# Four-layer graph network: edge gathers, segment scans, attention and node updates

A Trainium2 kernel in raw Bass, and a series of changes to it. Each change is traced through the code, then its result is given.

Edges are processed in NCH chunks, RING chunks per loop turn, in each of four layers. For every chunk the pool gathers the first columns of `rows` from `h_table` by indirect DMA, and the remaining `PE_COLS` columns come from TensorE. For those, layer 0 compares keys with `target` into `bit_hots`, the scalar engine casts them to `one_hots` and stores them in `hots`, and later layers reload them through `loaded_hots`; matmuls write the tiles to PSUM banks and `pick` moves them into `rows`. The vector engine forms messages, sums them by segment with a scan over `keeps`, and transposes them into `outs` for storing, after which a node phase gathers the sums and updates h. Separate semaphores count loads, casts, tiles, picks and stores, and buffer rotations wait on semaphore counts of this kind.

## The inputs

The reference program's inputs, by name, type and shape:

~~~text
x: float32 [12500, 32]
src: int32 [400000]
dst: int32 [400000]
edge_attr_3: float32 [400000, 3]
edge_attr_32: float32 [400000, 32]
edge_attr_5: float32 [400000, 5]
edge_weight1: float32 [400000, 1]
L1_gnn_Wq: float32 [32, 32]
L1_gnn_Wk: float32 [32, 32]
L1_gnn_Wv: float32 [32, 32]
L1_gnn_Wo: float32 [32, 32]
L2_gnn_W: float32 [32, 32]
L3_gnn_W: float32 [6, 8, 8]
~~~

## The kernel

This version passes the check below. Parts that the changes do not touch are left out, as marked.

~~~python
from contextlib import ExitStack
import math
import numpy as np
import concourse.bass as bass
from concourse import mybir
F32 = mybir.dt.float32
I32 = mybir.dt.int32
I16 = mybir.dt.int16
BF16 = mybir.dt.bfloat16
F32R = mybir.dt.float32r
ALU = mybir.AluOpType
ACT = mybir.ActivationFunctionType
AX_X = mybir.AxisListType.X
P = 128
D = 32
G = 4
J = 25
CH = D * J
RING = 5
LAYERS = 4
PT = 14
SH = 9
SINGLE, DIAG = 7, 3
COEFS = SINGLE + DIAG
PRODUCTS = 7
BIG = 1.0e30
FAR = -(2.0 ** 100)
H0 = 14
PE_COLS = ((8, 8, 8, 7, 8), (6, 6, 6, 6, 6), (7, 7, 7, 7, 8), (5, 5, 5, 4, 5))
PE_MAX = max(max(c) for c in PE_COLS)
BIT_BUFS = (3, 3, 4, 4)
LOOK = (3, 3, 4, 4)
TILE_BUFS = (3, 2, 4, 2)
TILE_BANKS = ((4, 5, 7), (4, 5), (2, 3, 4, 5), (4, 5))
LN_EPS = 1.0e-5
Z_EPS = 1.0e-6
START = 1
H0_BUF = (0, 1, 0, 1, 2)
SPANS = (slice(0, 512), slice(512, CH))
SINGLE_ROWS, SH_ROWS = 3 * G * SINGLE, 3 * G * COEFS
SPREAD_START = PRODUCTS * (RING - 1) + START
TILE_AFTER = (0, 2, 4, 5)
M_COL, Z_COL = D, D + D // 2
LAYER3_TERMS = [(0, 0), (0, 1), (1, 2), (1, 3), (2, 2), (2, 5), (3, 2), (3, 5), (4, 5), (5, 4), (6, 4)]
def gnn_kernel(nc, x_in, src_c, src_pe, dst_c, dst_p, dst_blocks, pattern_c, sh_c, wq, wk, wv, wo, w2, w3,
               c_ones, c_tri, c_group, c_iota, c_half, c_diag, c_sel, c_expand, c_mz, c_coupling, c_target, c_shift, out):
    KT = x_in.shape[1]
    NCH = src_c.shape[0]
    TURNS = NCH // RING
    PIECES = KT // PT
    N_PAD = KT * P
    GE = NCH * CH
    E = G * GE
    PC = PT * D
    H1 = KT // H0
    KEYS = PE_MAX * (NCH + 2)
    assert NCH % RING == 0 and KT % PT == 0 and all(sum(PE_COLS[l]) % b[l] == 0 for l in range(LAYERS) for b in (TILE_BUFS, BIT_BUFS))
    assert all(sum(PE_COLS[l]) % LOOK[l] == 0 and all(n <= m for n, m in zip(PE_COLS[l], PE_COLS[0])) for l in range(LAYERS))
    assert LOOK[0] == TILE_BUFS[0] and all(LOOK[l] == BIT_BUFS[l] for l in range(1, LAYERS))
    h_table = nc.dram_tensor("h_table", [N_PAD, D], F32, kind="Internal").ap()
    q_table = nc.dram_tensor("q_table", [N_PAD, D], F32, kind="Internal").ap()
    q_edges = nc.dram_tensor("q_edges", [E + N_PAD, D], F32, kind="Internal").ap()
    key_rows = nc.dram_tensor("key_rows", [NCH + 2, PE_MAX * P], I16, kind="Internal").ap()
    h0_rows = nc.dram_tensor("h0_rows", [NCH + 2, PE_MAX * P], I16, kind="Internal").ap()
    hots = nc.dram_tensor("hots", [NCH + 3, PE_MAX, P, H1 * P], BF16, kind="Internal").ap()
    keep_flat = nc.dram_tensor("keep_flat", [E], F32, kind="Internal").ap()
    keep_rows = keep_flat.rearrange("(g c k) -> c g k", g=G, c=NCH)
    sh_split = nc.dram_tensor("sh_split", [NCH, 3, G * SINGLE * CH], BF16, kind="Internal").ap()
    diag_split = nc.dram_tensor("diag_split", [NCH, 3, G * DIAG * CH], BF16, kind="Internal").ap()
    sums = nc.dram_tensor("sums", [E, D], F32, kind="Internal").ap()
    attn = nc.dram_tensor("attn", [E, 2 * D], F32, kind="Internal").ap()
# ... lines 72 to 74 left out
    with ExitStack() as ctx:
        def sb(name, shape, dt=F32):
            return ctx.enter_context(nc.sbuf_tensor(name, shape, dt))
        def sem(name):
            return ctx.enter_context(nc.semaphore(name))
        def sems(name, n=RING):
            return [sem(f"{name}{r}") for r in range(n)]
# ... lines 82 to 92 left out
        rows = sb("rows", [P, RING, CH])
        edge_in = sb("edge_in", [P, RING, CH])
        keep_in = sb("keep_in", [P, RING, CH])
        keeps = [keep_in[:, r, :] for r in range(RING)]
        outs = sb("outs", [P, RING, 2 * CH])
        node_rows = outs[:, :, :].rearrange("p r c -> p (r c)")
        h_parts = sb("h_parts", [P, 2, KT * D], F32R)
        keys = sb("keys", [P, RING, PE_MAX * P], I16)
        h0_of = sb("h0_of", [P, KEYS], I16)
        h0_mask = sb("h0_mask", [P, PE_MAX, H0])
        tile_rows = sb("tile_rows", [P, H0 * D])
        target = sb("target", [P, H1, 2], I16)
        one_hots = [sb(f"one_hot{b}", [P, H1, P], F32R) for b in range(max(TILE_BUFS))]
        bit_hots = [sb(f"bit_hot{b}", [P, H1, P], BF16)[:, :, :] for b in range(2)]
        loaded_hots = [keys[:, b, 0:H1 * P].bitcast(BF16).rearrange("p (h n) -> p h n", n=P) for b in range(4)]
        work = sb("work", [P, 14, CH])
        (hT, qT, keep, qh, prod, u, d, Z, ph, O, mz_m, mz, nb, s_sb) = (work[:, k, :] for k in range(14))
        one_hot_lo = work[:, 5:7, :].rearrange("p a c -> p (a c)").bitcast(BF16).rearrange("p (j n) -> p j n", n=P)
        one_hot_hi = work[:, 7:9, :].rearrange("p a c -> p (a c)").bitcast(BF16)[:, 0:J * KT]\
            .rearrange("p (j n) -> p j n", n=KT)
        node_work = work[:, 10:14, :].rearrange("p a c -> p (a c)")[:, 0:6 * PC].rearrange("p (a c) -> p a c", c=PC)
        h_new, nT, nt = node_work[:, 0:2, :], node_work[:, 2:4, :], node_work[:, 4:6, :]
        mx = sb("mx", [P, CH + 1])
        sh_parts = u[:, :].bitcast(BF16)[:, 0:3 * J * COEFS].rearrange("p (k e) -> p k e", k=3)
        sh_rest = d[:, 0:J * COEFS]
        shT = [row[0:SH_ROWS, h * (CH // 2):(h + 1) * (CH // 2)].bitcast(BF16) for row in (u, d, Z) for h in range(2)][0:RING]
        weighted = [qT, qh, prod, ph]
        nb_wide = work[:, 12:14, :].rearrange("p a c -> p (a c)")[:, 0:CH + 1]
        mz_parts = qh[:, 0:3 * P].rearrange("p (a m) -> p a m", m=P)
        h0_keys = [work[0:H0, k, h * 400:h * 400 + PE_COLS[1][0] * P // 2].bitcast(I16) for k, h in ((1, 0), (1, 1), (2, 0))]
        h0_hots = [work[:, k, h * 400:h * 400 + PE_COLS[1][0] * P // 2].bitcast(BF16) for k, h in ((8, 0), (8, 1), (9, 0))]
        far = work[:, 9, 400:400 + H0 * D // 2].bitcast(BF16)
        bit_hots.append(nb[:, 0:H1 * P // 2].bitcast(BF16).rearrange("p (h n) -> p h n", n=P))
        spare = work[:, 13, 6 * PC - 3 * CH:CH]
        samples = spare[:, 0:RING * J].bitcast(I32)
        dst_parts = spare[:, RING * J:RING * J + 2 * J].bitcast(I32).rearrange("p (a j) -> p a j", j=J)
        dst_pairs = spare[:, RING * J + 2 * J:RING * J + 4 * J].bitcast(I16).rearrange("p (a j b) -> p a j b", j=J, b=2)
        part_mean = prod[:, KT:5 * KT].rearrange("p (a k) -> p a k", k=KT)
        part_bias = hT[:, 0:4 * KT].rearrange("p (a k) -> p a k", k=KT)
        ones, tri, shift, corner = (mx[:, k * P:(k + 1) * P] for k in range(4))
        in_block = work[:, 5:9, :].rearrange("p a c -> p (a c)")[:, 0:KT * J].rearrange("p (k j) -> p k j", j=J)
        blocks = in_block.bitcast(I32)
        node_id, end = work[:, 9, 0:KT], work[:, 2, 0:KT]
        node_id_int = work[:, 9, KT:2 * KT].bitcast(I32)
        group_ones = sb("group_ones", [P, P])
        iota = sb("iota", [P, P], I16)
        half = sb("half", [P, 3])
        sel = sb("sel", [P, PRODUCTS, P], BF16)
        diag_of = sb("diag_of", [P, 2, J * DIAG])
        staged = [0]
        def stage(parts, *shape):
            n = int(np.prod(shape))
            at, staged[0] = staged[0], staged[0] + n
            flat = node_rows[0:parts, at:at + n]
            return flat if len(shape) == 1 else flat.rearrange("p (a b) -> p a b", b=shape[1])
# ... lines 148 to 169 left out
        psum = ctx.enter_context(nc.psum_tensor("psum", [P, 8 * 512], F32))
# ... lines 171 to 189 left out
        outs_ready, outs_stored = sems("outs_ready"), sems("outs_stored")
        one_hot_ready, counts_ready, counts_added = sem("one_hot_ready"), sem("counts_ready"), sem("counts_added")
        window_loaded, keep_made, keep_stored = sem("window_loaded"), sem("keep_made"), sem("keep_stored")
        prod_ready, score_ready, z_ready, mz_made, mz_loaded, nb_ready = sem("prod_ready"), sem("score_ready"), sem("z_ready"), sem("mz_made"), sem("mz_loaded"), sem("nb_ready")
        decay_in, decay_ready, p_in, p_ready = sem("decay_in"), sem("decay_ready"), sem("p_in"), sem("p_ready")
        mx_ready, rise_ready = sem("mx_ready"), sem("rise_ready")
        sh_made, sh_stored, shT_loaded = sem("sh_made"), sem("sh_stored"), sems("shT_loaded")
        bcast_ready, weighted_ready, weighted_used = sem("bcast_ready"), sem("weighted_ready"), sem("weighted_used")
        msg_scanned = sem("msg_scanned")
        mask_made = sem("mask_made")
        step = sem("step")
        h_ready, h_stored = sem("h_ready"), sems("h_stored", 2)
        q_ready, q_stored, q_scattered = sem("q_ready"), sem("q_stored"), sem("q_scattered")
        first_loaded, first_gathered, first_stored = sem("first_loaded"), sem("first_gathered"), sem("first_stored")
        node_index_ready, node_gathered = sem("node_index_ready"), sems("node_gathered", PIECES)
        border_loaded = sem("border_loaded")
        prep_lhs, prep_ps = sem("prep_lhs"), sem("prep_ps")
        var_ready, std_ready = sem("var_ready"), sem("std_ready")
        part_in, part_exp = sem("part_in"), sem("part_exp")
        mix_in, mix_ps, mix_out = sem("mix_in"), sem("mix_ps"), sem("mix_out")
        x_ready, x_stored = sem("x_ready"), sem("x_stored")
        block = ctx.enter_context(nc.Block())
        def use(l, t, more=0):
            return t + (l * TURNS + 1 + more)
        def gathers(l, t, r, more=0):
            each = 16 * (J - PE_COLS[l][r])
            return t * each + (each * (1 + more) + (16 * TURNS * (J - PE_COLS[l - 2][r]) if l >= 2 else 0))
        per_turn = [sum(c) for c in PE_COLS]
        tile_base = [sum(TURNS * per_turn[k] + PE_COLS[k][0] for k in range(l)) for l in range(LAYERS + 1)]
        def first_tile(l, chunk):
            return chunk // RING * per_turn[l] + sum(PE_COLS[l][0:chunk % RING])
        def tiles(l, chunk, which):
            return [first_tile(l, chunk) + q for q in which if q < PE_COLS[l][chunk % RING]]
        def place(l, i):
            chunk = max(c for c in range(3 * RING) if first_tile(l, c) <= i)
            return chunk, i - first_tile(l, chunk)
        one_hot_base = [tile_base[l] + sum(LOOK[0:l]) for l in range(LAYERS + 1)]
        def hots_of(l, t, i):
            chunk, q = place(l, i)
            c = bass.ds(chunk if t is None else t * RING + chunk, 1)
            return hots[c, PE_MAX - PE_COLS[l][chunk % RING] + q, :, :].rearrange("o p n -> (o p) n")
        def stores_of(t, i):
            n = i // BIT_BUFS[0] + 1
            return (n if t is None else t * (per_turn[0] // BIT_BUFS[0]) + n) * 16
        def loads_before(l, b):
            return sum(TURNS * per_turn[k] // BIT_BUFS[k] + (PE_COLS[k][0] + 3 * BIT_BUFS[k] - 2 - b) // BIT_BUFS[k]
                       for k in range(1, l) if b < BIT_BUFS[k])
        def loads_of(l, t, i):
            n = loads_before(l, i % BIT_BUFS[l]) + i // BIT_BUFS[l] + 1
            return (n if t is None else t * (per_turn[l] // BIT_BUFS[l]) + n) * 16
        def tile_no(base, l, t, i):
            return base[l] + i if t is None else t * per_turn[l] + (base[l] + i)
        def keys_use(l, t, chunk):
            n = l * (TURNS + (1 if chunk % RING < 2 else 0)) + chunk // RING + 1
            return n if t is None else t + n
        def h0_use(t, chunk):
            r = chunk % RING
            b = H0_BUF[r]
            n = chunk // RING * H0_BUF.count(b) + H0_BUF[0:r + 1].count(b)
            return b, n if t is None else t * H0_BUF.count(b) + n
        def h0_made(t, chunk):
            return chunk + 1 + START if t is None else t * RING + (chunk + 1 + START)
        def h0_before(t, chunk):
            r = chunk % RING
            back = min(k for k in range(1, RING + 1) if H0_BUF[r - k] == H0_BUF[r])
            return chunk - back + 1 + START if t is None else t * RING + (chunk - back + 1 + START)
        def chunk_no(l, t, r, more=0):
            return t * RING + (l * NCH + r + 1 + more)
        @block.sync
        def _(sp):
# ... lines 260 to 277 left out
            def store_h(n):
                q = n % PIECES
                sp.wait_ge(h_ready, n + 1)
                sp.dma_start(h_table[q * PT * P:(q + 1) * PT * P, :].rearrange("(k p) f -> p k f", p=P),
                             h_new[:, n % 2, :].rearrange("p (k f) -> p k f", f=D)).then_inc(h_stored[n % 2], 16)
# ... lines 283 to 285 left out
            sp.dma_start(key_rows.rearrange("c k -> (c k)").rearrange("(p n) -> p n", p=P), key_i16).then_inc(keys_stored, 16)
            sp.dma_start(h0_rows.rearrange("c k -> (c k)").rearrange("(p n) -> p n", p=P), h0_i16).then_inc(h0_stored, 16)
            def load_keys(l, t, chunk):
                n = PE_COLS[l][chunk % RING] * P
                c = bass.ds(chunk if t is None else t * RING + chunk, 1)
                sp.dma_start(keys[:, chunk % RING, 0:n], key_rows[c, PE_MAX * P - n:PE_MAX * P].broadcast_to([P, n]))\
                    .then_inc(keys_loaded[chunk % RING], 16)
            for l in range(LAYERS):
# ... lines 294 to 303 left out
                with sp.Fori(0, TURNS) as t:
                    for r in range(RING):
# ... lines 306 to 309 left out
                        for g in range(G):
                            sp.dma_start(keeps[r][D * g:D * g + D, :],
                                         keep_rows[c, g, :].broadcast_to([D, CH])).then_inc(keep_loaded[r], 16)
                        if l == 0:
                            sp.wait_ge(edge_used[r], t + START)
# ... lines 315 to 327 left out
                        if l == 0:
                            sp.wait_ge(one_hot_made, tile_no(one_hot_base, l, t, first_tile(l, max(r - 2, 0)) + START))
                            load_keys(l, t, r + 2)
                for r in range(RING):
                    sp.wait_ge(outs_stored[r], 16 * (l + 1) * TURNS + START)
                if l == 1:
                    last = attn_chunks[NCH - 1:NCH, D - 1:3 * D:D, (J - 1) * 2 * D:J * 2 * D]
                    sp.dma_start(border[:, :, :], last.broadcast_to([P, 3, 2 * D])).then_inc(border_loaded, 16)
                else:
                    last = sums_chunks[NCH - 1:NCH, D - 1:3 * D:D, (J - 1) * D:J * D]
                    sp.dma_start(border[:, :, 0:D], last.broadcast_to([P, 3, D])).then_inc(border_loaded, 16)
                for q in range(PIECES):
                    if l < LAYERS - 1:
                        store_h((l + 1) * PIECES + q)
                    if l == 0:
                        sp.wait_ge(q_ready, q + 1)
                        sp.dma_start(q_table[q * PT * P:(q + 1) * PT * P, :].rearrange("(k p) f -> p k f", p=P),
                                     node_rows[:, q * PC:(q + 1) * PC].rearrange("p (k f) -> p k f", f=D)).then_inc(q_stored, 16)
                    if l == LAYERS - 1:
                        sp.wait_ge(x_ready, q + 1)
                        sp.dma_start(out[:, q * PT:(q + 1) * PT, :], xs[:, q * PT:(q + 1) * PT, :]).then_inc(x_stored, 16)
            sp.wait_ge(x_stored, 16 * PIECES)
        @block.gpsimd
        def _(pool):
            for l in range(LAYERS):
                if l == 0:
                    pool.wait_ge(keep_made, 1)
                if l == 1:
                    pool.wait_ge(q_zeroed, 16 * TURNS)
                    for q in range(PIECES):
                        pool.wait_ge(q_ready, q + 1)
                        for k in range(q * PT, (q + 1) * PT):
                            nc.gpsimd.indirect_dma_start(
                                out=q_edges[:, :], out_offset=bass.IndirectOffsetOnAxis(ap=begin_row[:, k:k + 1], axis=0),
                                in_=node_rows[:, k * D:(k + 1) * D], in_offset=None).then_inc(q_scattered, 16)
                    pool.wait_ge(first_loaded, 16)
                    pool.wait_ge(q_stored, 16 * PIECES)
                    nc.gpsimd.indirect_dma_start(
                        out=first_q[:, :], out_offset=None, in_=q_table[:, :],
                        in_offset=bass.IndirectOffsetOnAxis(ap=first_idx[:, :], axis=0)).then_inc(first_gathered, 16)
                    pool.wait_ge(first_gathered, 16)
                    pool.wait_ge(q_scattered, 16 * KT)
                    pool.dma_start(q_chunks[0, 0:P:D, 0:D], first_q[:, :]).then_inc(first_stored, 16)
                for a in range(2):
                    pool.wait_ge(h_stored[a], 16 * ((PIECES * (l + 1) + 1 - a) // 2))
                pool.wait_ge(parts_ready, PIECES * (l + 1))
                with pool.Fori(0, TURNS) as t:
                    for r in range(RING):
                        pool.wait_ge(rows_used[r], use(l, t, START - 1))
                        pool.wait_ge(idx_loaded[r], use(l, t) * 16)
                        pool.sem_inc(chunk_begun, 1)
                        for j in range(J - PE_COLS[l][r]):
                            nc.gpsimd.indirect_dma_start(
                                out=rows[:, r, j * D:(j + 1) * D], out_offset=None, in_=h_table[:, :],
                                in_offset=bass.IndirectOffsetOnAxis(ap=idx[:, r, j:j + 1], axis=0)).then_inc(rows_gathered[l % 2][r], 16)
                if l == 0:
                    pool.wait_ge(block_ready, 1)
                    for k in range(KT):
                        nc.gpsimd.indirect_dma_start(
                            out=blocks[:, k, :], out_offset=None, in_=dst_blocks[:, :],
                            in_offset=bass.IndirectOffsetOnAxis(ap=end_row[:, k:k + 1], axis=0)).then_inc(block_gathered, 16)
                    pool.wait_ge(node_index_ready, 1)
                for r in range(RING):
                    pool.wait_ge(outs_stored[r], 16 * (l + 1) * TURNS + START)
                table, width = (attn, 2 * D) if l == 1 else (sums, D)
                for k in range(KT):
                    nc.gpsimd.indirect_dma_start(
                        out=node_rows[:, k * width:(k + 1) * width], out_offset=None, in_=table[:, :],
                        in_offset=bass.IndirectOffsetOnAxis(ap=end_row[:, k:k + 1], axis=0)).then_inc(node_gathered[k // PT], 16)
        @block.scalar
        def _(act):
            for s in (*outs_stored, msg_scanned, sh_stored):
                act.sem_inc(s, START)
            def std(n):
                act.wait_ge(var_ready, n + 1)
                nc.scalar.activation(ln[:, 2, :], ln[:, 1, :], ACT.Sqrt, bias=eps[:, :], scale=1.0 / D).then_inc(std_ready, 1)
            def mix_copy(n, scale):
                act.wait_ge(mix_ps, n + 1)
                nc.scalar.activation(nT[:, 1, :], node_ps[:, 0:PC], ACT.Copy, scale=scale).then_inc(mix_out, 1)
            def store(l, t, r, chunks, width):
                act.wait_ge(outs_ready[r], use(l, t))
                act.dma_start(chunks[bass.ds(t * RING + r, 1)].rearrange("o p c -> (o p) c"),
                              outs[:, r, 0:width]).then_inc(outs_stored[r], 16)
            def cast_one_hot(l, t, i):
                if l == 0:
                    act.wait_ge(one_hot_made, tile_no(one_hot_base, l, t, i + 1 + START))
                    nc.scalar.activation(one_hots[i % LOOK[l]][:, :, :], bit_hots[i % BIT_BUFS[l]], ACT.Copy).then_inc(one_hot_cast, 1)
                    act.dma_start(hots_of(l, t, i), bit_hots[i % BIT_BUFS[l]].rearrange("p h n -> p (h n)"))\
                        .then_inc(hot_stored[i % BIT_BUFS[l]], 16)
                else:
                    act.wait_ge(hot_loaded[i % BIT_BUFS[l]], loads_of(l, t, i))
                    if t is not None or i >= LOOK[l]:
                        act.wait_ge(tile_ready, tile_no(tile_base, l, t, i + 1 - LOOK[l]))
                    nc.scalar.activation(one_hots[i % LOOK[l]][:, :, :], loaded_hots[i % BIT_BUFS[l]], ACT.Copy).then_inc(one_hot_cast, 1)
                    if t is not None or i > 0:
                        act.wait_ge(one_hot_cast, tile_no(one_hot_base, l, t, i))
                        load_hot(l, t, i + BIT_BUFS[l] - 1)
            def load_hot(l, t, i):
                b = i % BIT_BUFS[l]
                act.dma_start(loaded_hots[b].rearrange("p h n -> p (h n)"), hots_of(l, t, i)).then_inc(hot_loaded[b], 16)
            def load_first(l):
                if l == 1:
                    for b in range(BIT_BUFS[0]):
                        act.wait_ge(hot_stored[b], 16 * ((one_hot_base[1] + BIT_BUFS[0] - 1 - b) // BIT_BUFS[0]))
                    act.wait_ge(one_hot_made, one_hot_base[1] + START)
                else:
# ... lines 434 to 438 left out
            def cast_first(l):
                if l > 0:
                    act.wait_ge(parts_ready, PIECES * (l + 1))
                for i in range(PE_COLS[l][0] + LOOK[l]):
                    cast_one_hot(l, None, i)
            def cast_next(l, t, r, which):
                for i in tiles(l, r + 1, which):
                    cast_one_hot(l, t, i + LOOK[l])
# ... lines 447 to 449 left out
            for c in range(NCH + 1, NCH + 3):
                act.dma_start(hots[c].rearrange("k p n -> p k n"),
                              qT.bitcast(BF16)[:, 0:H1 * P].unsqueeze(1).broadcast_to([P, PE_MAX, H1 * P])).then_inc(hots_zeroed, 16)
            act.wait_ge(keep_made, 1)
            act.dma_start(keep_flat.rearrange("(p n) -> p n", p=P), keep_all).then_inc(keep_stored, 16)
            cast_first(0)
            act.wait_ge(hots_zeroed, 32)
            with act.Fori(0, TURNS) as t:
                act.dma_start(q_edges[bass.ds(t * (RING * P * J), RING * P * J), :].rearrange("(p r a) f -> p r (a f)", p=P, r=RING),
                              qT.unsqueeze(1).broadcast_to([P, RING, CH])).then_inc(q_zeroed, 16)
                for r in range(RING):
                    cast_next(0, t, r, range(PE_MAX))
                    store(0, t, r, sums_chunks, CH)
            load_first(1)
            for q in range(PIECES):
                std(PIECES + q)
                mix_copy(q, float(D) ** -0.5)
            def load_h0(t, chunk):
                b, _ = h0_use(t, chunk)
                c = bass.ds(chunk if t is None else t * RING + chunk, 1)
                n = PE_COLS[1][chunk % RING] * P
                act.dma_start(h0_keys[b], h0_rows[c, PE_MAX * P - n:PE_MAX * P].broadcast_to([H0, n])).then_inc(h0_loaded[b], 16)
            act.wait_ge(parts_ready, PIECES * 2)
            act.wait_ge(h0_stored, 16)
            act.wait_ge(q_zeroed, 16 * TURNS)
            for chunk in range(2):
                load_h0(None, chunk)
            cast_first(1)
            with act.Fori(0, TURNS) as t:
                for r in range(RING):
                    n = chunk_no(0, t, r)
                    act.wait_ge(h0_hot_made, h0_before(t, r + 2))
                    load_h0(t, r + 2)
                    act.wait_ge(keep_loaded[r], use(1, t) * (16 * G))
# ... lines 484 to 520 left out
        def _(pe):
# ... lines 522 to 527 left out
            def tile_at(base, l, c, i, each):
                return base[l] + i if c is None else c * each + (base[l] + i)
            def gather_tile(l, c, i, each=None):
                b, hot = i % TILE_BUFS[l], i % LOOK[l]
                pe.wait_ge(one_hot_cast, tile_at(one_hot_base, l, c, i + 1, each or PE_COLS[l][0]))
                if c is not None or i >= TILE_BUFS[l]:
                    pe.wait_ge(tile_used, tile_at(tile_base, l, c, i + 1 - TILE_BUFS[l], each or PE_COLS[l][0]))
                if l == 1:
                    chunk, q = place(l, i)
                    if q == 0:
                        pe.wait_ge(h0_hot_made, h0_made(c, chunk))
                    nc.tensor.matmul(banks[TILE_BANKS[l][b]][:, 0:H0 * D], h0_hots[H0_BUF[chunk % RING]][:, q * P:(q + 1) * P],
                                     far, start=True, stop=False)
# ... lines 541 to 546 left out
            def gather_first(l):
                pe.wait_ge(parts_ready, PIECES * (l + 1))
                for i in range(PE_COLS[l][0]):
                    gather_tile(l, None, i)
# ... lines 551 to 568 left out
            def mix(n, weight):
                pe.wait_ge(mix_in, n + 1)
                nc.tensor.matmul(node_ps[:, 0:PC], weight[:, :], nT[:, 0, :], start=True, stop=True).then_inc(mix_ps, 1)
# ... lines 572 to 600 left out
            def spread(t, r, n):
                pe.wait_ge(weighted_ready, t * (RING * PRODUCTS) + (r * PRODUCTS + max(n - 1, 0) + START))
                if n == 0:
                    pe.wait_ge(shT_loaded[r], t * 32 + 32)
                for cols in SPANS:
                    last = nc.tensor.matmul(bcast[n % 2][:, cols], sel[0:SH_ROWS, n, :], shT[r][:, cols], start=True, stop=True)
                last.then_inc(bcast_ready, 1)
# ... lines 608 to 629 left out
        def _(v):
# ... lines 631 to 633 left out
            def link(ins):
                steps[0] += 1
                ins.then_inc(step, 1)
                v.wait_ge(step, steps[0])
            def by_edge(ap):
                return ap.rearrange("p (i j) -> p j i", j=J)
            def pairs(ap):
                return ap.rearrange("p a (n b) -> p a n b", b=2)
            def spread_over(ap, n):
                return ap.unsqueeze(2).broadcast_to([P, ap.shape[1], n])
# ... lines 644 to 650 left out
            def parts_of(q):
                return [h_parts[:, k, q * PC:(q + 1) * PC].rearrange("p (f k) -> p k f", f=D) for k in range(2)]
            def layer_norm(n, q):
# ... lines 654 to 666 left out
                nc.vector.scalar_tensor_tensor(out=h.rearrange("p (k f) -> p k f", f=D), in0=xc, scalar=0.0,
                                               in1=spread_over(ln[:, 3, :], D), op0=ALU.max, op1=ALU.mult).then_inc(h_ready, 1)
                v.wait_ge(h_ready, n + 1)
                high, low = parts_of(q)
# ... lines 671 to 692 left out
            link(nc.vector.tensor_copy(samples, dst_window[:, J:E // P + 1:J]))
            nc.vector.tensor_tensor(keep_all, dst_window[:, 1:E // P + 1], dst_window[:, 0:E // P], ALU.is_equal).then_inc(keep_made, 1)
            v.wait_ge(keep_made, 1)
            def make_one_hot(l, t, i):
                chunk, q = place(l, i)
                v.wait_ge(keys_loaded[chunk % RING], keys_use(l, t, chunk) * 16)
                by_pair = [P, H1, P // 2, 2]
                if t is not None or i >= BIT_BUFS[l]:
                    v.wait_ge(one_hot_cast, tile_no(one_hot_base, l, t, i + 1 - BIT_BUFS[l]))
                    v.wait_ge(hot_stored[i % BIT_BUFS[l]], stores_of(t, i - BIT_BUFS[l]))
                nc.vector.tensor_tensor(pairs(bit_hots[i % BIT_BUFS[l]]),
                                        pairs(keys[:, chunk % RING, q * P:(q + 1) * P].unsqueeze(1)).broadcast_to(by_pair),
                                        target[:, :, :].unsqueeze(2).broadcast_to(by_pair), ALU.is_equal).then_inc(one_hot_made, 1)
            def mask_h0(l, t, chunk):
                n = PE_COLS[l][chunk % RING]
                at = chunk * PE_MAX + PE_MAX - n
                of = h0_of[:, bass.ds(at if t is None else t * (RING * PE_MAX) + at, n)]
                nc.vector.tensor_tensor(h0_mask[:, 0:n, :], of.unsqueeze(2).broadcast_to([P, n, H0]),
                                        iota[:, 0:H0].unsqueeze(1).broadcast_to([P, n, H0]), ALU.is_equal).then_inc(mask_made, 1)
            def make_h0_hot(t, chunk):
                b, n = h0_use(t, chunk)
                v.wait_ge(h0_loaded[b], n * 16)
                nc.vector.tensor_scalar(h0_hots[b][0:H0, :], h0_keys[b], half[0:H0, 2:3], None, ALU.is_equal).then_inc(h0_hot_made, 1)
            def pick(l, t, i):
                (chunk, q), b = place(l, i), i % TILE_BUFS[l]
                if l == 1:
                    v.wait_ge(tile_ready, tile_no(tile_base, l, t, i + 1))
                    j = J - PE_COLS[l][chunk % RING] + q
                    nc.vector.reduce_max(rows[:, chunk % RING, j * D:(j + 1) * D],
                                         banks[TILE_BANKS[l][b]][:, 0:H0 * D].rearrange("p (f h) -> p f h", f=D),
                                         axis=AX_X).then_inc(tile_used, 1)
                    v.wait_ge(tile_used, tile_no(tile_base, l, t, i + 1))
                    v.sem_inc(picked, 1)
                    return
                if q == 0:
                    mask_h0(l, t, chunk)
                    v.wait_ge(mask_made, (t * RING if t is not None else 0) + (max(l - 1, 0) * (NCH + 1) + chunk + 1))
                v.wait_ge(tile_ready, tile_no(tile_base, l, t, i + 1))
                if t is not None or tile_base[l] + i > 0:
                    v.wait_ge(picked, tile_no(tile_base, l, t, i))
                nc.vector.tensor_tensor(tile_rows[:, :].rearrange("p (f h) -> p f h", f=D),
                                        banks[TILE_BANKS[l][b]][:, 0:H0 * D].rearrange("p (f h) -> p f h", f=D),
                                        h0_mask[:, q:q + 1, :].broadcast_to([P, D, H0]), ALU.mult).then_inc(tile_used, 1)
                if l == 0:
                    make_one_hot(l, t, i + TILE_BUFS[l])
                v.wait_ge(tile_used, tile_no(tile_base, l, t, i + 1))
                j = J - PE_COLS[l][chunk % RING] + q
                nc.vector.reduce_sum(rows[:, chunk % RING, j * D:(j + 1) * D], tile_rows[:, :].rearrange("p (f h) -> p f h", f=D),
                                     axis=AX_X).then_inc(picked, 1)
            def pick_first(l):
                if l == 0:
                    for i in range(TILE_BUFS[l]):
                        make_one_hot(l, None, i)
                for i in range(PE_COLS[l][0]):
                    pick(l, None, i)
            def pick_next(l, t, r, which):
                for i in tiles(l, r + 1, which):
                    pick(l, t, i)
            def wait_rows(l, t, r):
                v.wait_ge(rows_gathered[l % 2][r], gathers(l, t, r))
                v.wait_ge(picked, tile_no(tile_base, l, t, first_tile(l, r + 1)))
# ... lines 754 to 783 left out
            def last_of(ap):
                return ap[:, CH - 1:CH]
# ... lines 786 to 811 left out
            with v.Fori(0, TURNS) as t:
                for r in range(RING):
                    at = [0]
                    def then(ins, r=r, at=at, t=t):
                        at[0] += 1
                        ins.then_inc(step, 1)
                        v.wait_ge(step, t * (RING * per_chunk) + (steps0 + r * per_chunk + at[0]))
                    pick_next(0, t, r, range(2))
                    wait_rows(0, t, r)
# ... lines 821 to 836 left out
            A = [work[:, k, 0:KT] for k in (3, 4, 5, 6, 7, 8, 9)]
# ... lines 838 to 882 left out
            v.wait_ge(node_index_ready, 1)
            def piece(q, width=D, at=0):
                return node_rows[:, q * PT * width:(q + 1) * PT * width].rearrange("p (k f) -> p k f", f=width)[:, :, at:at + D]
            agg = nt[:, 0, :].rearrange("p (k f) -> p k f", f=D)
            part = nt[:, 1, :].rearrange("p (k f) -> p k f", f=D)
            def parts_sum(rows_of_piece, weights):
                link(nc.vector.tensor_tensor(agg, rows_of_piece, spread_over(weights[:, 0, :], D), ALU.mult))
                for g in range(3):
                    link(nc.vector.tensor_tensor(part, spread_over(weights[:, g + 1, :], D),
                                                 border[:, g:g + 1, 0:D].broadcast_to([P, PT, D]), ALU.mult))
                    link(nc.vector.tensor_tensor(agg, agg, part, ALU.add))
            def mixed(n, rows_in, rows_out):
                nc.vector.transpose(nT[:, 0, :], rows_in).then_inc(mix_in, 1)
                v.wait_ge(mix_out, n + 1)
                return nc.vector.transpose(rows_out, nT[:, 1, :])
            def add_h(summand, q):
                high, low = parts_of(q)
                whole = nT[:, 0, :].rearrange("p (k f) -> p k f", f=D)
                link(nc.vector.tensor_tensor(whole, high, low, ALU.add))
                link(nc.vector.tensor_tensor(agg, summand, whole, ALU.add))
            def node_start(l, q):
                if q == 0:
                    v.wait_ge(border_loaded, 16 * (l + 1))
                    v.wait_ge(one_hot_cast, one_hot_base[l + 1])
                v.wait_ge(node_gathered[q], 16 * PT * (l + 1))
                return xs[:, q * PT:(q + 1) * PT, :], slice(q * PT, (q + 1) * PT)
# ... lines 909 to 936 left out
            def attend(t, r):
                at, n = [0], chunk_no(0, t, r)
                row = outs[:, r, :].rearrange("p (j f) -> p j f", j=J)
                def then(ins):
                    at[0] += 1
                    ins.then_inc(step, 1)
                    v.wait_ge(step, t * (RING * per_chunk1) + (steps1 + r * per_chunk1 + at[0]))
                v.wait_ge(keep_loaded[r], use(1, t) * (16 * G))
                then(nc.vector.tensor_tensor_scan(qh_ps, keeps[r], in_ps, last_of(qh_ps), ALU.mult, ALU.add))
                nc.vector.tensor_tensor(prod, qh_ps, hT, ALU.mult).then_inc(prod_ready, 1)
                pick_next(1, t, r, range(2))
                v.wait_ge(nb_ready, n)
# ... lines 949 to 967 left out
            def turn_mz(t, r):
                make_h0_hot(t, r + 2)
                v.wait_ge(mz_made, chunk_no(0, t, r))
                row = outs[:, r, :].rearrange("p (j f) -> p j f", j=J)
                nc.vector.transpose(row[:, :, D:2 * D], by_edge(acc_wide)).then_inc(outs_ready[r], 1)
                v.wait_ge(outs_ready[r], use(1, t))
# ... lines 974 to 986 left out
            for q in range(PIECES):
# ... lines 988 to 993 left out
                for g in range(3):
                    link(nc.vector.scalar_tensor_tensor(out=w[:, g + 1, :], in0=part_mask[:, g + 1, ks], scalar=border[:, g, M_COL:M_COL + 1],
                                                        in1=part_bias[:, g + 1, ks], op0=ALU.mult, op1=ALU.add))
                    link(nc.vector.tensor_tensor(top, top, w[:, g + 1, :], ALU.max))
                nc.vector.tensor_tensor(w, w, top.unsqueeze(1).broadcast_to([P, 4, PT]), ALU.subtract).then_inc(part_in, 1)
                v.wait_ge(part_exp, q + 1)
                link(nc.vector.tensor_tensor(w, w, part_mask[:, :, ks], ALU.mult))
# ... lines 1001 to 1012 left out
            def plain_chunk(l, t, r, messages, then):
                v.wait_ge(keep_loaded[r], use(l, t) * (16 * G))
                then(nc.vector.tensor_tensor_scan(acc_wide, keeps[r], messages, last_of(acc_wide), ALU.mult, ALU.add))
                v.sem_inc(keep_used[r], 1)
                v.wait_ge(outs_stored[r], t * 16 + (l * TURNS * 16 + START))
                nc.vector.transpose(outs[:, r, 0:CH], by_edge(acc_wide)).then_inc(outs_ready[r], 1)
                v.wait_ge(outs_ready[r], use(l, t))
# ... lines 1020 to 1023 left out
            with v.Fori(0, TURNS) as t:
                for r in range(RING):
                    at = [0]
                    def then(ins, r=r, at=at, t=t):
                        at[0] += 1
                        ins.then_inc(step, 1)
                        v.wait_ge(step, t * (RING * per_chunk2) + (steps2 + r * per_chunk2 + at[0]))
                    v.wait_ge(edge_loaded[r], use(2, t) * 16)
                    v.wait_ge(sh_stored, t * (32 * RING) + (32 * r + START))
# ... lines 1033 to 1058 left out
            def next_rows(t, r):
                r1, more = (r + 1) % RING, (r + 1) // RING
                v.wait_ge(rows_gathered[1][r1], gathers(3, t, r1, more))
                v.wait_ge(picked, tile_no(tile_base, 3, t, first_tile(3, r + 2)))
                nc.vector.transpose(by_edge(hT), rows[:, r1, :]).then_inc(rows_used[r1], 1)
                v.wait_ge(rows_used[r1], use(3, t, START + more))
            def weigh(t, r, n):
                at = r * PRODUCTS + n
                v.wait_ge(bcast_ready, t * (RING * PRODUCTS) + (at + 1 + SPREAD_START))
                v.wait_ge(weighted_used, t * (RING * PRODUCTS) + (at + START))
                nc.vector.tensor_tensor(weighted[n % 4], bcast[n % 2], hT, ALU.mult).then_inc(weighted_ready, 1)
            def tensor_product(t, r):
# ... lines 1071 to 1078 left out
            def scan_messages(t, r):
                v.wait_ge(weighted_used, t * (RING * PRODUCTS) + ((r + 1) * PRODUCTS + 2 + START))
                v.wait_ge(keep_loaded[r], use(3, t) * (16 * G))
                nc.vector.tensor_tensor_scan(O, keeps[r], acc_wide, last_of(O), ALU.mult, ALU.add).then_inc(msg_scanned, 1)
                v.wait_ge(msg_scanned, t * RING + (r + 1 + START))
                v.sem_inc(keep_used[r], 1)
            def turn_messages(t, r):
                v.wait_ge(outs_stored[r], t * 16 + (3 * TURNS * 16 + START))
                nc.vector.transpose(outs[:, r, 0:CH], by_edge(O)).then_inc(outs_ready[r], 1)
                v.wait_ge(outs_ready[r], use(3, t))
# ... lines 1089 to 1116 left out
def coupling_coefficients():
# ... lines 1118 to 1128 left out
    def complex_cg(l1, l2, l3):
        C = np.zeros((2 * l1 + 1, 2 * l2 + 1, 2 * l3 + 1), np.complex128)
        for m1 in range(-l1, l1 + 1):
            for m2 in range(-l2, l2 + 1):
                if -l3 <= m1 + m2 <= l3:
                    C[m1 + l1, m2 + l2, m1 + m2 + l3] = coefficient(l1, m1, l2, m2, l3, m1 + m2)
        return C
# ... lines 1136 to 1146 left out
    for l1, l2, l3 in ((0, 0, 0), (0, 1, 1), (1, 0, 1), (1, 1, 0), (1, 1, 1), (2, 1, 1)):
        C = np.einsum("ij,kl,mn,ikn->jlm", to_real(l1), to_real(l2), np.conj(to_real(l3)).T, complex_cg(l1, l2, l3)).real
        found.append(((l1, l2, l3), (C / np.linalg.norm(C)).astype(np.float32)))
    return found
def constants(KT):
# ... lines 1152 to 1189 left out
    C = cg[5][1].astype(np.float64)
# ... lines 1191 to 1213 left out
_INS = ("x_in", "src_c", "src_pe", "dst_c", "dst_p", "dst_blocks", "pattern_c", "sh_c", "wq", "wk", "wv", "wo", "w2", "w3",
        "c_ones", "c_tri", "c_group", "c_iota", "c_half", "c_diag", "c_sel", "c_expand", "c_mz", "c_coupling", "c_target", "c_shift")
def laid_out(a):
    n, e = a["x"].shape[0], a["src"].shape[0]
    KT = -(-n // (P * PT)) * PT
    NCH = e // (G * CH)
    assert NCH * G * CH == e and NCH % RING == 0
    def by_chunk(edges):
        return edges.reshape(G, NCH, D, J, -1).transpose(1, 0, 2, 3, 4).reshape(NCH, P, -1)
# ... lines 1223 to 1241 left out
def kernel(**inputs):
# ... lines 1243 to 1247 left out
    args = [nc.dram_tensor(name, a.shape, mybir.dt.from_np(a.dtype), kind="ExternalInput").ap() for name, a in arrays.items()]
    args.append(nc.dram_tensor("out", arrays["x_in"].shape, F32, kind="ExternalOutput").ap())
# ... lines 1250 to 1254 left out
~~~

## The check

Each version is built for the chip and then run in the instruction-level simulator with its race detector on. The run must end, and the outputs must be finite and agree with the reference within bounds. A version can fail by a data race (a PSUM bank conflict among them), a semaphore race, a deadlock, NaN or inf, wrong values, a read of memory that it has not written, or a refusal by the build. The simulator fills memory that was never written with NaN and refuses most reads of bytes that still belong to an earlier tile.

## Change 1, to the kernel above

This one passes the check and is taken as given; some later changes start from it.

~~~diff
--- before.py
+++ after.py
@@ -26,12 +26,13 @@
 BIG = 1.0e30
 FAR = -(2.0 ** 100)
 H0 = 14
-PE_COLS = ((8, 8, 8, 7, 8), (6, 6, 6, 6, 6), (7, 7, 7, 7, 8), (5, 5, 5, 4, 5))
+PE_COLS = ((8, 8, 8, 8, 8), (7, 7, 6, 6, 6), (8, 8, 8, 8, 8), (6, 6, 5, 5, 6))
+PACE = 288
 PE_MAX = max(max(c) for c in PE_COLS)
-BIT_BUFS = (3, 3, 4, 4)
-LOOK = (3, 3, 4, 4)
-TILE_BUFS = (3, 2, 4, 2)
-TILE_BANKS = ((4, 5, 7), (4, 5), (2, 3, 4, 5), (4, 5))
+BIT_BUFS = (4, 4, 4, 4)
+LOOK = (4, 4, 4, 4)
+TILE_BUFS = (4, 2, 4, 2)
+TILE_BANKS = ((4, 5, 7, 6), (4, 5), (2, 3, 4, 5), (4, 5))
 LN_EPS = 1.0e-5
 Z_EPS = 1.0e-6
 START = 1
@@ -39,7 +40,7 @@
 SPANS = (slice(0, 512), slice(512, CH))
 SINGLE_ROWS, SH_ROWS = 3 * G * SINGLE, 3 * G * COEFS
 SPREAD_START = PRODUCTS * (RING - 1) + START
-TILE_AFTER = (0, 2, 4, 5)
+TILE_AFTER = (0, 2, 3, 4, 5)
 M_COL, Z_COL = D, D + D // 2
 LAYER3_TERMS = [(0, 0), (0, 1), (1, 2), (1, 3), (2, 2), (2, 5), (3, 2), (3, 5), (4, 5), (5, 4), (6, 4)]
 def gnn_kernel(nc, x_in, src_c, src_pe, dst_c, dst_p, dst_blocks, pattern_c, sh_c, wq, wk, wv, wo, w2, w3,
@@ -119,9 +120,12 @@
         weighted = [qT, qh, prod, ph]
         nb_wide = work[:, 12:14, :].rearrange("p a c -> p (a c)")[:, 0:CH + 1]
         mz_parts = qh[:, 0:3 * P].rearrange("p (a m) -> p a m", m=P)
-        h0_keys = [work[0:H0, k, h * 400:h * 400 + PE_COLS[1][0] * P // 2].bitcast(I16) for k, h in ((1, 0), (1, 1), (2, 0))]
-        h0_hots = [work[:, k, h * 400:h * 400 + PE_COLS[1][0] * P // 2].bitcast(BF16) for k, h in ((8, 0), (8, 1), (9, 0))]
-        far = work[:, 9, 400:400 + H0 * D // 2].bitcast(BF16)
+        h0_width = max(PE_COLS[1]) * P // 2
+        h0_keys = [work[0:H0, k, at:at + h0_width].bitcast(I16) for k, at in ((1, 0), (2, 0), (13, CH - h0_width))]
+        h0_hots = [work[:, k, at:at + h0_width].bitcast(BF16) for k, at in ((8, 0), (9, 0), (11, CH - h0_width))]
+        far = work[:, 9, h0_width:h0_width + H0 * D // 2].bitcast(BF16)
+        pace = sb("pace", [P, PACE])
+        bit_hots.append(mz[:, CH - H1 * P // 2:CH].bitcast(BF16).rearrange("p (h n) -> p h n", n=P))
         bit_hots.append(nb[:, 0:H1 * P // 2].bitcast(BF16).rearrange("p (h n) -> p h n", n=P))
         spare = work[:, 13, 6 * PC - 3 * CH:CH]
         samples = spare[:, 0:RING * J].bitcast(I32)
@@ -208,6 +212,7 @@
         part_in, part_exp = sem("part_in"), sem("part_exp")
         mix_in, mix_ps, mix_out = sem("mix_in"), sem("mix_ps"), sem("mix_out")
         x_ready, x_stored = sem("x_ready"), sem("x_stored")
+        pause_begun, pause_ended = sem("pause_begun"), sem("pause_ended")
         block = ctx.enter_context(nc.Block())
         def use(l, t, more=0):
             return t + (l * TURNS + 1 + more)
@@ -215,6 +220,9 @@
             each = 16 * (J - PE_COLS[l][r])
             return t * each + (each * (1 + more) + (16 * TURNS * (J - PE_COLS[l - 2][r]) if l >= 2 else 0))
         per_turn = [sum(c) for c in PE_COLS]
+        def pauses(l, t, r, j):
+            before = sum(TURNS * (RING * J - per_turn[k]) for k in range(l))
+            return t * (RING * J - per_turn[l]) + (before + sum(J - PE_COLS[l][k] for k in range(r)) + j + START)
         tile_base = [sum(TURNS * per_turn[k] + PE_COLS[k][0] for k in range(l)) for l in range(LAYERS + 1)]
         def first_tile(l, chunk):
             return chunk // RING * per_turn[l] + sum(PE_COLS[l][0:chunk % RING])
@@ -349,6 +357,7 @@
             sp.wait_ge(x_stored, 16 * PIECES)
         @block.gpsimd
         def _(pool):
+            pool.sem_inc(pause_ended, START)
             for l in range(LAYERS):
                 if l == 0:
                     pool.wait_ge(keep_made, 1)
@@ -380,6 +389,9 @@
                             nc.gpsimd.indirect_dma_start(
                                 out=rows[:, r, j * D:(j + 1) * D], out_offset=None, in_=h_table[:, :],
                                 in_offset=bass.IndirectOffsetOnAxis(ap=idx[:, r, j:j + 1], axis=0)).then_inc(rows_gathered[l % 2][r], 16)
+                            pool.wait_ge(pause_ended, pauses(l, t, r, j))
+                            pool.sem_inc(pause_begun, 1)
+                            nc.gpsimd.memset(pace[:, :], 0.0).then_inc(pause_ended, 1)
                 if l == 0:
                     pool.wait_ge(block_ready, 1)
                     for k in range(KT):
@@ -468,7 +480,7 @@
                 b, _ = h0_use(t, chunk)
                 c = bass.ds(chunk if t is None else t * RING + chunk, 1)
                 n = PE_COLS[1][chunk % RING] * P
-                act.dma_start(h0_keys[b], h0_rows[c, PE_MAX * P - n:PE_MAX * P].broadcast_to([H0, n])).then_inc(h0_loaded[b], 16)
+                act.dma_start(h0_keys[b][:, 0:n], h0_rows[c, PE_MAX * P - n:PE_MAX * P].broadcast_to([H0, n])).then_inc(h0_loaded[b], 16)
             act.wait_ge(parts_ready, PIECES * 2)
             act.wait_ge(h0_stored, 16)
             act.wait_ge(q_zeroed, 16 * TURNS)
@@ -712,7 +724,8 @@
             def make_h0_hot(t, chunk):
                 b, n = h0_use(t, chunk)
                 v.wait_ge(h0_loaded[b], n * 16)
-                nc.vector.tensor_scalar(h0_hots[b][0:H0, :], h0_keys[b], half[0:H0, 2:3], None, ALU.is_equal).then_inc(h0_hot_made, 1)
+                w = PE_COLS[1][chunk % RING] * P
+                nc.vector.tensor_scalar(h0_hots[b][0:H0, 0:w], h0_keys[b][:, 0:w], half[0:H0, 2:3], None, ALU.is_equal).then_inc(h0_hot_made, 1)
             def pick(l, t, i):
                 (chunk, q), b = place(l, i), i % TILE_BUFS[l]
                 if l == 1:
~~~

## Change 2, on top of change 1

~~~diff
--- before.py
+++ after.py
@@ -103,7 +103,7 @@
         h0_mask = sb("h0_mask", [P, PE_MAX, H0])
         tile_rows = sb("tile_rows", [P, H0 * D])
         target = sb("target", [P, H1, 2], I16)
-        one_hots = [sb(f"one_hot{b}", [P, H1, P], F32R) for b in range(max(TILE_BUFS))]
+        one_hots = [sb(f"one_hot{b}", [P, H1, P], F32R) for b in range(max(LOOK))]
         bit_hots = [sb(f"bit_hot{b}", [P, H1, P], BF16)[:, :, :] for b in range(2)]
         loaded_hots = [keys[:, b, 0:H1 * P].bitcast(BF16).rearrange("p (h n) -> p h n", n=P) for b in range(4)]
         work = sb("work", [P, 14, CH])
@@ -125,7 +125,7 @@
         h0_hots = [work[:, k, at:at + h0_width].bitcast(BF16) for k, at in ((8, 0), (9, 0), (11, CH - h0_width))]
         far = work[:, 9, h0_width:h0_width + H0 * D // 2].bitcast(BF16)
         pace = sb("pace", [P, PACE])
-        bit_hots.append(mz[:, CH - H1 * P // 2:CH].bitcast(BF16).rearrange("p (h n) -> p h n", n=P))
+        bit_hots.append(prod[:, 0:H1 * P // 2].bitcast(BF16).rearrange("p (h n) -> p h n", n=P))
         bit_hots.append(nb[:, 0:H1 * P // 2].bitcast(BF16).rearrange("p (h n) -> p h n", n=P))
         spare = work[:, 13, 6 * PC - 3 * CH:CH]
         samples = spare[:, 0:RING * J].bitcast(I32)
~~~

The change sizes `one_hots` by `max(LOOK)` and moves the third entry of `bit_hots` from the tail of `mz` to the start of `prod`. Two things are to be checked: whether every cast and `hot_stored` DMA reading that entry has ended before `part_mean` or `A` rewrites `prod`, and whether nothing else writes `prod[:, 0:H1 * P // 2]` while layer 0 makes and uses one-hots.

`prod`'s new entry is `bit_hots[2]`. Layer 0 makes `one_hot_base[1]` = 40 * TURNS + 12 one-hots over four entries, so entry 2 is used 10 * TURNS + 3 times. Each use is read by the cast, counted in `one_hot_cast`, and by a DMA, counted in `hot_stored[2]`. `make_one_hot` waits for `stores_of(t, i - BIT_BUFS[l])`, one use back, so its last wait covers 10 * TURNS + 2 stores. The wait for the final store is in `load_first(1)`, on the scalar engine.

With KT = 14 * H1, `part_mean` spans columns 14 * H1 to 70 * H1 of `prod`; the entry spans 0 to 64 * H1. `A`, whose second entry is `prod[:, 0:KT]`, is set up right after the layer-0 loop. There the vector engine has not waited for the last store, so writing `part_mean` or `A` overwrites bytes that DMA may still be reading. `node_start` comes later, and its `one_hot_cast` wait counts casts.

`attend` and `weigh` write `prod` in layers 1 and 3, after the one-hots. The endangered one-hot lies past `tile_base[1]`, so no sum on a chip uses it; the race stands.

Verdict: it fails with a data race.

Result: the version failed with a data race.

~~~text
RaceCondition: Single-core race (core 0)
WRITE(work) without proper synchronization with prior op READ(work) that updates hot_stored2 to 4048, but this WRITE only waited on hot_stored2 >= 4032. The prior op is SDMA packets on HWDGE queue of Activation (qActDynamicHW) engines 0,1,2,3,4,5,6,7,8,9,10,11,12,13,14,15 (#1162 on engine 0).
Prior Instruction I-6296 : ACT DMACopy out=[dt.bfloat16@hots_set:R[Activation_tmp_6294][[896, 128], [1, 896]], R64[Activation_bcreg1_lo:Activation_bcreg1_hi]] in=[dt.bfloat16@work_set+6400:[[22400, 128], [1, 896]], R64[Activation_bcreg1_lo:Activation_bcreg1_hi]] queue=qActDynamicHW mode=Copy oob_is_err=True cce_op=AluOpType.bypass single_packet=False ant_dge_precooked=True  update:S[hot_stored2]+=16
[cut]
~~~

## Change 3, on top of change 1

~~~diff
--- before.py
+++ after.py
@@ -26,7 +26,7 @@
 BIG = 1.0e30
 FAR = -(2.0 ** 100)
 H0 = 14
-PE_COLS = ((8, 8, 8, 8, 8), (7, 7, 6, 6, 6), (8, 8, 8, 8, 8), (6, 6, 5, 5, 6))
+PE_COLS = ((8, 8, 8, 8, 8), (6, 6, 5, 5, 6), (8, 8, 8, 8, 8), (5, 5, 5, 4, 5))
 PACE = 288
 PE_MAX = max(max(c) for c in PE_COLS)
 BIT_BUFS = (4, 4, 4, 4)
@@ -103,7 +103,7 @@
         h0_mask = sb("h0_mask", [P, PE_MAX, H0])
         tile_rows = sb("tile_rows", [P, H0 * D])
         target = sb("target", [P, H1, 2], I16)
-        one_hots = [sb(f"one_hot{b}", [P, H1, P], F32R) for b in range(max(TILE_BUFS))]
+        one_hots = [sb(f"one_hot{b}", [P, H1, P], F32R) for b in range(max(LOOK))]
         bit_hots = [sb(f"bit_hot{b}", [P, H1, P], BF16)[:, :, :] for b in range(2)]
         loaded_hots = [keys[:, b, 0:H1 * P].bitcast(BF16).rearrange("p (h n) -> p h n", n=P) for b in range(4)]
         work = sb("work", [P, 14, CH])
@@ -389,9 +389,6 @@
                             nc.gpsimd.indirect_dma_start(
                                 out=rows[:, r, j * D:(j + 1) * D], out_offset=None, in_=h_table[:, :],
                                 in_offset=bass.IndirectOffsetOnAxis(ap=idx[:, r, j:j + 1], axis=0)).then_inc(rows_gathered[l % 2][r], 16)
-                            pool.wait_ge(pause_ended, pauses(l, t, r, j))
-                            pool.sem_inc(pause_begun, 1)
-                            nc.gpsimd.memset(pace[:, :], 0.0).then_inc(pause_ended, 1)
                 if l == 0:
                     pool.wait_ge(block_ready, 1)
                     for k in range(KT):
~~~

The change lowers the PE columns of layers 1 and 3, sizes `one_hots` by `max(LOOK)`, and removes the wait, increment and memset after each gather. Two things are to be checked: whether no remaining instruction waits on a `pause_begun` or `pause_ended` count that those lines supplied, and whether the new `PE_COLS` sums keep every `TILE_BUFS`, `LOOK` and `BIT_BUFS` rotation aligned from turn to turn.

In the version it starts from, the pool alone uses the pause semaphores: `pool.sem_inc(pause_ended, START)`, then per gather a wait on `pause_ended`, an increment of `pause_begun` and a memset that increments `pause_ended`. The wait is deleted together with the increments that fed it. What stays is one increment, which blocks nothing, and `pauses`, whose caller has gone. The memset wrote `pace`, not `rows`; each gather still posts 16 to `rows_gathered`, and `gathers` counts the same `J - PE_COLS[l][r]` gathers that the pool issues.

The columns per turn are now 40, 28, 40 and 24. Depth 4 in `LOOK` and `BIT_BUFS` divides them into 10, 7, 10 and 6 rotations; `TILE_BUFS` (4, 2, 4, 2) gives 10, 14, 10 and 12. Thus `i % depth` names the same entry in every turn, and `per_turn[l] // BIT_BUFS[l]` in `loads_of` is exact.

`tiles` drops a removed column from both `cast_next` and `pick_next`, and the pool gathers it instead. `max(LOOK)` and `max(TILE_BUFS)` are both 4, so `one_hots` keeps its entries.

Verdict: it passes the check.

Result: the version passed the check.

## Change 4, on top of change 3

~~~diff
--- before.py
+++ after.py
@@ -26,13 +26,13 @@
 BIG = 1.0e30
 FAR = -(2.0 ** 100)
 H0 = 14
-PE_COLS = ((8, 8, 8, 8, 8), (6, 6, 5, 5, 6), (8, 8, 8, 8, 8), (5, 5, 5, 4, 5))
+PE_COLS = ((8, 8, 8, 7, 8), (7, 7, 6, 6, 6), (8, 8, 8, 7, 8), (6, 6, 5, 5, 6))
 PACE = 288
 PE_MAX = max(max(c) for c in PE_COLS)
-BIT_BUFS = (4, 4, 4, 4)
-LOOK = (4, 4, 4, 4)
-TILE_BUFS = (4, 2, 4, 2)
-TILE_BANKS = ((4, 5, 7, 6), (4, 5), (2, 3, 4, 5), (4, 5))
+BIT_BUFS = (3, 4, 3, 4)
+LOOK = (3, 4, 3, 4)
+TILE_BUFS = (3, 2, 3, 2)
+TILE_BANKS = ((4, 5, 7), (4, 5), (3, 4, 5), (4, 5))
 LN_EPS = 1.0e-5
 Z_EPS = 1.0e-6
 START = 1
@@ -125,7 +125,6 @@
         h0_hots = [work[:, k, at:at + h0_width].bitcast(BF16) for k, at in ((8, 0), (9, 0), (11, CH - h0_width))]
         far = work[:, 9, h0_width:h0_width + H0 * D // 2].bitcast(BF16)
         pace = sb("pace", [P, PACE])
-        bit_hots.append(mz[:, CH - H1 * P // 2:CH].bitcast(BF16).rearrange("p (h n) -> p h n", n=P))
         bit_hots.append(nb[:, 0:H1 * P // 2].bitcast(BF16).rearrange("p (h n) -> p h n", n=P))
         spare = work[:, 13, 6 * PC - 3 * CH:CH]
         samples = spare[:, 0:RING * J].bitcast(I32)
@@ -212,7 +211,6 @@
         part_in, part_exp = sem("part_in"), sem("part_exp")
         mix_in, mix_ps, mix_out = sem("mix_in"), sem("mix_ps"), sem("mix_out")
         x_ready, x_stored = sem("x_ready"), sem("x_stored")
-        pause_begun, pause_ended = sem("pause_begun"), sem("pause_ended")
         block = ctx.enter_context(nc.Block())
         def use(l, t, more=0):
             return t + (l * TURNS + 1 + more)
@@ -220,9 +218,6 @@
             each = 16 * (J - PE_COLS[l][r])
             return t * each + (each * (1 + more) + (16 * TURNS * (J - PE_COLS[l - 2][r]) if l >= 2 else 0))
         per_turn = [sum(c) for c in PE_COLS]
-        def pauses(l, t, r, j):
-            before = sum(TURNS * (RING * J - per_turn[k]) for k in range(l))
-            return t * (RING * J - per_turn[l]) + (before + sum(J - PE_COLS[l][k] for k in range(r)) + j + START)
         tile_base = [sum(TURNS * per_turn[k] + PE_COLS[k][0] for k in range(l)) for l in range(LAYERS + 1)]
         def first_tile(l, chunk):
             return chunk // RING * per_turn[l] + sum(PE_COLS[l][0:chunk % RING])
@@ -357,7 +352,6 @@
             sp.wait_ge(x_stored, 16 * PIECES)
         @block.gpsimd
         def _(pool):
-            pool.sem_inc(pause_ended, START)
             for l in range(LAYERS):
                 if l == 0:
                     pool.wait_ge(keep_made, 1)
~~~

The change resets `PE_COLS`, uses three buffers in layers 0 and 2 and four `BIT_BUFS` and `LOOK` buffers in layers 1 and 3, and drops the `mz` entry of `bit_hots` and the pause code. Two things are to be checked: whether `loads_before` counts each `hot_loaded` semaphore exactly as the depth alternates, and whether `one_hots` and `bit_hots` hold an entry for every index taken.

`load_hot` posts 16 to `hot_loaded[i % BIT_BUFS[l]]`. At depth B, cast i > 0 loads index i + B - 1, so indices below B belong to `load_first`. Layer 1 casts up to 32 * TURNS + 10 and loads up to 32 * TURNS + 13: 8 * TURNS plus 4, 4, 3, 3 on the four semaphores, which is (17 - b) // 4 in `loads_before`. Layer 2 loads up to 39 * TURNS + 12: 13 * TURNS plus 5, 4, 4, which is (15 - b) // 3. It never loads b = 3, and `if b < BIT_BUFS[k]` skips that term. Layer 3 therefore starts from exact counts. The steps per turn, 32 / 4, 39 / 3 and 28 / 4, are whole.

`bit_hots` is indexed by `i % 3`, in layer 0 only, and holds two buffers of its own plus the `nb` entry. `one_hots` is indexed up to 3 in layers 1 and 3; `max(LOOK)` is 4, so it has that entry although `max(TILE_BUFS)` is now 3. Layer 0's `i + TILE_BUFS[l]` matches its `LOOK` of 3. The last pause increment goes together with its semaphores, leaving no dangling use.

Verdict: it passes the check.

Result: the version passed the check.
